# A change to a kernel

A Trainium2 kernel in raw Bass for eight cores. Each change is traced through the code before it is run; then its result is given, and at the end why.

## The inputs

The reference program's inputs, by name, type and shape, before any split over the cores:

~~~text
dense_ctx: float32 [512, 16]
ids: int32 [512, 39]
tbl_0: float32 [125000, 16]
tbl_1: float32 [1000, 16]
tbl_2: float32 [125000, 16]
tbl_3: float32 [125000, 16]
tbl_4: float32 [125000, 16]
tbl_5: float32 [125000, 16]
tbl_6: float32 [1250, 16]
tbl_7: float32 [1250, 16]
tbl_8: float32 [12500, 16]
tbl_9: float32 [1250, 16]
tbl_10: float32 [1000, 16]
tbl_11: float32 [12500, 16]
tbl_12: float32 [125000, 16]
tbl_13: float32 [125000, 16]
tbl_14: float32 [1000, 16]
tbl_15: float32 [1250, 16]
tbl_16: float32 [12500, 16]
tbl_17: float32 [1000, 16]
tbl_18: float32 [125000, 16]
tbl_19: float32 [12500, 16]
tbl_20: float32 [125000, 16]
tbl_21: float32 [125000, 16]
tbl_22: float32 [125000, 16]
tbl_23: float32 [125000, 16]
tbl_24: float32 [1000, 16]
tbl_25: float32 [125000, 16]
tbl_26: float32 [1000, 16]
tbl_27: float32 [12500, 16]
tbl_28: float32 [125000, 16]
tbl_29: float32 [12500, 16]
tbl_30: float32 [1250, 16]
tbl_31: float32 [1250, 16]
tbl_32: float32 [1000, 16]
tbl_33: float32 [1250, 16]
tbl_34: float32 [1250, 16]
tbl_35: float32 [12500, 16]
tbl_36: float32 [1250, 16]
tbl_37: float32 [12500, 16]
tbl_38: float32 [1250, 16]
W_top1: float32 [400, 512]
b_top1: float32 [512]
W_top2: float32 [512, 256]
b_top2: float32 [256]
W_top3: float32 [256, 1]
L0_rec_W0: float32 [128, 1521]
L0_rec_b0: float32 [128]
L0_rec_W1: float32 [128, 4992]
L0_rec_b1: float32 [128]
L0_rec_W2: float32 [128, 4992]
L0_rec_b2: float32 [128]
~~~

## The kernel

This version passes the check below.

~~~python
from contextlib import ExitStack
import numpy as np
import concourse.bass as bass
from concourse import mybir
ALU = mybir.AluOpType
ACT = mybir.ActivationFunctionType
AX_X = mybir.AxisListType.X
F32 = mybir.dt.float32
F32R = mybir.dt.float32r
I32 = mybir.dt.int32
CORES = 8
P = 128
BANK = 512
BATCH, F, D = 512, 39, 16
H = 128
B = BATCH // CORES
TILE_B = P // D
TILES = B // TILE_B
SINGLES = 2
GATHERS = 3
GATHER_F = F // GATHERS
ROWS = TILE_B * GATHER_F
NGATHER = TILES * GATHERS
SPREAD_GROUPS = [(2, 5), (5, TILES)]
def spread_group_of(t):
    return [a <= t < b for a, b in SPREAD_GROUPS].index(True)
NDELTA = (F + 1) // 2
PAIRS = NDELTA * F
CHUNK_DELTAS = P // F
PAIR_ROWS = CHUNK_DELTAS * F
PAIR_CHUNKS = -(-NDELTA // CHUNK_DELTAS)
PAD_PAIRS = PAIR_CHUNKS * PAIR_ROWS
QUAD_PARTS = [[(0, 2), (2, 4), (4, PAIR_CHUNKS)], [(0, 4), (4, PAIR_CHUNKS)]]
WRAPPED = F + NDELTA - 1
WRAPPED_ROWS = F + PAIR_CHUNKS * CHUNK_DELTAS - 1
WRAPPED_F = WRAPPED_ROWS - F - GATHER_F
JC = BANK // H
CHUNKS = -(-F // JC)
FIELDS = [list(range(c * JC, min(F, c * JC + JC))) for c in range(CHUNKS)]
VBANKS = 5
V_AT, SIDE_AT, QUAD_AT = [2, 3, 0, 1, 6], 4, [7, 5]
LAST_G2_AT, STRIPS = 2, 4
STRIP_B = TILE_B // STRIPS
STRIP = P // STRIPS
ACT_CHUNKS = [[1, 3, 5, 7, 9]] + [[2, 5, 8]] * 2 + [[1, 4, 6, 8]] * 4 + [[0, 2, 4]]
DVE_CHUNKS = [[c for c in range(CHUNKS) if c not in a] for a in ACT_CHUNKS]
NPROD = max(len(a) for a in ACT_CHUNKS)
G2_FIRST = 12
G2_FIELDS = [(0, G2_FIRST), (G2_FIRST, F + 1)]
FE = F + 1
K_TOP = 3
N1, N2 = 512, 256
M1, M2 = N1 // P, N2 // P
WIDE = 96
QUARTER = 32
QUARTERS = P // QUARTER
HALF_B = QUARTER
HALF_T = HALF_B // TILE_B
COL_B0, COL_B2, COL_BT1 = 0, 1, 2
COL_BT2 = COL_BT1 + M1
COL_WT3 = COL_BT2 + M2
NCOLS = COL_WT3 + M2
CONST_IDENT, CONST_TILE = 0, P
CONST_BSEL = CONST_TILE + TILE_B
CONST_JSEL = CONST_BSEL + TILE_B
CONST_FOLD = CONST_JSEL + GATHER_F
NCONST = CONST_FOLD + HALF_B
X0_AT = (PAIR_CHUNKS - QUAD_PARTS[1][0][1]) * P
SIDE_X1, SIDE_G2 = 0, P
SPREAD_EMB_AT = 0
PAIR_PRODUCTS_AT = 3
TURN_AT = 4
TURN_OUT_AT = 5
FORM_AT = {(0, 1): 1, (1, 0): 2, (2, 0): 3, (2, 7): 4, (3, 5): 5, (4, 3): 6, (5, 3): 7}
FIRST_AT = {(1, 1): 2, (2, 1): 3, (2, 8): 4, (3, 6): 5, (4, 4): 6, (5, 4): 7}
PRODUCTS_AT = {(1, 2): 2, (2, 2): 3, (2, 9): 4, (3, 8): 5, (4, 6): 6, (5, 6): 7}
G2_AT = {(2, 1): 0, (3, 1): 1, (4, 1): 2, (4, 9): 3, (5, 9): 4, (6, 9): 5, (7, 7): 6}
Z1_AT = 5
W2_AT = {6: (0, 2), 7: (4, 6, 8)}
LAYER0_FROM = [6, 5, 5] + [2] * (TILES - 3)
LAYER0_PARTS = [range(0, 3), range(3, 5), range(5, 7)]
SPREAD_IN = {3: 0, 6: 1}
Z3_TILE, Z3_AT = 6, 4
W1_AHEAD = [2] * 4 + [4] * (CHUNKS - 4)
LO_FIRST = 4
B1_AT = 4
WARM = [16, 4, 1, 0]
GATHER_STEPS = [9, 13, 17, 21, NGATHER]
def parts_done(t, n):
    return sum(len(QUAD_PARTS[u]) for u in range(t)) + n
def x0_done(t):
    return 2 * min(t, SINGLES) + max(t - SINGLES, 0) + 1
def dve_chunk(t, c):
    return c in DVE_CHUNKS[t]
def sums_done(t, c):
    before = sum(len(FIELDS[x]) for u in range(t) for x in DVE_CHUNKS[u])
    return before + sum(len(FIELDS[x]) for x in DVE_CHUNKS[t] if x <= c)
def muls_done(t, k):
    before = sum(len(FIELDS[x]) for u in range(t) for x in ACT_CHUNKS[u])
    return before + sum(len(FIELDS[x]) for x in ACT_CHUNKS[t][:k + 1])
def partials_done(t, i):
    return sum(len(ACT_CHUNKS[u]) + 1 for u in range(t)) + i
def build_program():
    return bass.Bass("TRN2", target_bir_lowering=False)
def bass_dlrm(nc, table, index, consts, cols, w0, b1, w1, w2, dense, wt1_h, wt1_d, wt2_h, y):
    ctx = ExitStack()
    with ctx:
        def sb(name, shape, dt=F32):
            return ctx.enter_context(nc.sbuf_tensor(name, shape, dt))
        def sem(name):
            return ctx.enter_context(nc.semaphore(name))
        index_raw = sb("index_raw", [ROWS, 2, NGATHER], I32)
        row_of = sb("row_of", [ROWS, NGATHER], I32)
        const_sb = sb("const_sb", [P, NCONST])
        col_sb = sb("col_sb", [P, NCOLS])
        ident = const_sb[:, CONST_IDENT:CONST_IDENT + P]
        tile_mask = const_sb[:, CONST_TILE:CONST_TILE + TILE_B]
        sample_mask = const_sb[0:ROWS, CONST_BSEL:CONST_BSEL + TILE_B]
        parts_fold = const_sb[:, CONST_FOLD:CONST_FOLD + HALF_B]
        field_select = const_sb[0:ROWS, CONST_JSEL:CONST_JSEL + GATHER_F]
        b1_row = sb("b1_row", [P, H])
        emb = sb("emb", [ROWS, NGATHER, D])
        emb_spread = sb("emb_spread", [ROWS, SINGLES, GATHERS, TILE_B, D])
        x0 = sb("x0", [P, TILES, WRAPPED])
        spread = sb("spread", [P, TILES, TILE_B, FE])
        quad_t = sb("quad_t", [P, 2, PAD_PAIRS])
        quad = sb("quad", [PAIR_ROWS, 2, PAIR_CHUNKS * P])
        w0_raw = sb("w0_raw", [PAIR_ROWS, 2, PAIR_CHUNKS * H])
        x0_rows = nc.dram_tensor("x0_rows", (TILES - SINGLES, WRAPPED_ROWS, P), F32, kind="Internal").ap()
        pair_second = w0_raw
        choose = sb("choose", [F, CHUNK_DELTAS, F])
        w0_sum = sb("w0_sum", [PAIR_ROWS, PAIR_CHUNKS * H])
        w_raw = sb("w_raw", [P, F * H])
        w1_hi = sb("w1_hi", [P, F * H], F32R)
        w1_lo = sb("w1_lo", [P, F * H], F32R)
        w2_sb = sb("w2_sb", [P, F * H])
        x1_hi = sb("x1_hi", [P, TILES, P], F32R)
        x1_lo = sb("x1_lo", [P, TILES, P], F32R)
        acc = sb("acc", [P, 2, 2 * H])
        prod = sb("prod", [P, 2, NPROD, JC * H])
        partial = sb("partial", [P, 2, JC * H])
        x2 = sb("x2", [P, 2, H])
        g2_flat = sb("g2_flat", [P, F * B + WIDE])
        g2_sb = g2_flat[:, 0:FE * B].rearrange("p (j b) -> p j b", b=B)
        z2 = g2_flat[:, F * B:F * B + WIDE]
        b0_x16 = sb("b0_x16", [P, 1])
        b2_x16 = sb("b2_x16", [P, 1])
        z1_raw = sb("z1_raw", [P, B])
        z1 = sb("z1", [P, WIDE])
        z3_parts = sb("z3_parts", [P, 2, H])
        z3 = sb("z3", [P, WIDE])
        dense_sb = sb("dense_sb", [D, WIDE])
        wt1 = sb("wt1", [P, K_TOP, N1])
        wt1_dense = sb("wt1_dense", [D, N1])
        wt2 = sb("wt2", [P, M1, N2])
        h1 = sb("h1", [P, M1, WIDE])
        h2 = sb("h2", [P, M2, WIDE])
        y_row = sb("y_row", [1, B])
        ps = ctx.enter_context(nc.psum_tensor("ps", [P, 8, BANK], F32))
        side = ps[:, SIDE_AT, :]
        quad_ps = [ps[:, at, :] for at in QUAD_AT]
        def v(g):
            return ps[:, V_AT[g % VBANKS], :]
        x0_ps = quad_ps[1][:, X0_AT:X0_AT + F]
        def quad_part_ps(t, a, b):
            half = QUAD_PARTS[1][0][1]
            if t == 0 and a < QUAD_PARTS[0][0][1]:
                return v(1)[0:PAIR_ROWS, a * P:b * P]
            if a < half:
                return quad_ps[0][0:PAIR_ROWS, a * P:b * P]
            return quad_ps[1][0:PAIR_ROWS, (a - half) * P:(b - half) * P]
        idle_ps = v(0)[:, 0:P]
        pair_first = quad_ps[1][0:PAIR_ROWS, 0:P]
        x1_ps = [side[:, SIDE_X1:SIDE_X1 + P] if t < SINGLES else quad_ps[0][:, 0:P] for t in range(TILES)]
        g2_ps = side[:, SIDE_G2:SIDE_G2 + TILE_B * FE]
        g2_last_ps = ps[:, LAST_G2_AT:LAST_G2_AT + STRIPS, 0:STRIP_B * FE]
        h1_ps = [(quad_ps[0] if c < M1 // 2 else v(2))[:, (c % 2) * WIDE:(c % 2 + 1) * WIDE] for c in range(M1)]
        z3_parts_ps = [quad_ps[1][:, 0:H], v(3)[:, 0:H]]
        z3_ps = [quad_ps[1][:, H:H + HALF_B], v(3)[:, H:H + HALF_B]]
        h2_ps = [v(4)[:, 0:WIDE], side[:, 0:WIDE]]
        y_ps = quad_ps[1][0:1, 0:WIDE]
        s_index, s_const, s_cols, s_b1, s_w0 = (sem(n) for n in ("s_index", "s_const", "s_cols", "s_b1", "s_w0"))
        s_w1 = [sem(f"s_w1_{c}") for c in range(CHUNKS)]
        s_w2 = sem("s_w2")
        s_top, s_out = sem("s_top"), sem("s_out")
        s_field = [[sem(f"s_field{t}_{n}") for n in range(GATHERS)] for t in range(SINGLES)]
        s_gathered = [sem(f"s_gathered{t}") for t in range(SINGLES, TILES)]
        s_x0_rows = [sem(f"s_x0_rows{t}") for t in range(SINGLES, TILES)]
        s_pairs = [sem(f"s_pairs{t}") for t in range(SINGLES, TILES)]
        s_row_of = sem("s_row_of")
        s_ready = sem("s_ready")
        s_zeros = sem("s_zeros")
        s_w0_sum = sem("s_w0_sum")
        s_w1_hi, s_w1_lo = sem("s_w1_hi"), sem("s_w1_lo")
        s_scaled = sem("s_scaled")
        s_emb_spread = sem("s_emb_spread")
        s_x0_ps = sem("s_x0_ps")
        s_x0 = sem("s_x0")
        s_spread = sem("s_spread")
        s_spread_group = sem("s_spread_group")
        s_quad_t = sem("s_quad_t")
        s_quad_ps = sem("s_quad_ps")
        s_quad = sem("s_quad")
        s_quad_rows = sem("s_quad_rows")
        s_first = sem("s_first")
        s_choose = sem("s_choose")
        s_x1_ps = sem("s_x1_ps")
        s_x1_hi, s_x1_lo = sem("s_x1_hi"), sem("s_x1_lo")
        s_z1 = sem("s_z1")
        s_v = sem("s_v")
        s_sum = sem("s_sum")
        s_mul = sem("s_mul")
        s_partial = sem("s_partial")
        s_x2 = sem("s_x2")
        s_g2_ps = sem("s_g2_ps")
        s_g2 = sem("s_g2")
        s_g2_last = sem("s_g2_last")
        s_z1_full = sem("s_z1_full")
        s_z3_parts_ps, s_z3_parts = sem("s_z3_parts_ps"), sem("s_z3_parts")
        s_z3_ps, s_z3 = sem("s_z3_ps"), sem("s_z3")
        s_h1_ps, s_h2_ps, s_y_ps = sem("s_h1_ps"), sem("s_h2_ps"), sem("s_y_ps")
        s_h1_act, s_h1_dve, s_h2_act, s_h2_dve = (sem(n) for n in ("s_h1_act", "s_h1_dve", "s_h2_act", "s_h2_dve"))
        s_y = sem("s_y")
        def chunk_cols(c):
            return slice(FIELDS[c][0] * H, (FIELDS[c][-1] + 1) * H)
        block = ctx.enter_context(nc.Block())
        @block.sync
        def _(sp):
            sp.dma_start(index_raw[:, :, :], index).then_inc(s_index, 16)
            sp.dma_start(const_sb[:, :], consts).then_inc(s_const, 16)
            sp.dma_start(w0_raw[:, :, :], w0).then_inc(s_w0, 16)
            sp.dma_start(col_sb[:, :], cols).then_inc(s_cols, 16)
            for c in range(CHUNKS):
                if c >= W1_AHEAD[c]:
                    sp.wait_ge(s_w1[c - W1_AHEAD[c]], 16)
                if c == B1_AT:
                    sp.dma_start(b1_row[:, :], b1.broadcast_to([P, H])).then_inc(s_b1, 16)
                sp.dma_start(w_raw[:, chunk_cols(c)], w1[:, chunk_cols(c)]).then_inc(s_w1[c], 16)
            def lay_w2(c):
                a, b = FIELDS[c][0] * H, (FIELDS[c + 1][-1] + 1) * H
                sp.dma_start(w2_sb[:, a:b], w2[:, a:b]).then_inc(s_w2, 16)
            def lay_rows(t):
                g = t * GATHERS
                sp.wait_ge(s_gathered[t - SINGLES], 16 * GATHERS)
                sp.dma_start(x0_rows[t - SINGLES, 0:F, :].rearrange("(g f) (b d) -> (f b) g d", g=GATHERS, d=D),
                             emb[:, g:g + GATHERS, :]).then_inc(s_x0_rows[t - SINGLES], 16)
                for at, one, n in ((F, g, GATHER_F), (F + GATHER_F, g + 1, WRAPPED_F)):
                    sp.dma_start(x0_rows[t - SINGLES, at:at + n, :].rearrange("f (b d) -> (f b) d", d=D),
                                 emb[0:n * TILE_B, one, :]).then_inc(s_x0_rows[t - SINGLES], 16)
            def lay_pairs(t):
                rows = x0_rows[t - SINGLES, :, :]
                sp.wait_ge(s_x0_rows[t - SINGLES], 48)
                if t - 2 >= SINGLES:
                    sp.wait_ge(s_quad_rows, t - 1 - SINGLES)
                else:
                    sp.wait_ge(s_w0_sum, 1)
                for e in range(CHUNK_DELTAS):
                    second = bass.AP(tensor=rows.tensor, offset=rows.offset + e * P,
                                     ap=[[P, F], [CHUNK_DELTAS * P, PAIR_CHUNKS], [1, P]])
                    sp.dma_start(pair_second[e * F:(e + 1) * F, t % 2, :].rearrange("j (c p) -> j c p", p=P),
                                 second).then_inc(s_pairs[t - SINGLES], 16)
            for t in range(SINGLES, TILES):
                lay_rows(t)
                lay_pairs(t)
                for c in W2_AT.get(t, ()):
                    lay_w2(c)
            sp.wait_ge(s_zeros, 1)
            sp.dma_start(dense_sb[:, 0:B], dense).then_inc(s_top, 16)
            sp.dma_start(wt1_dense[:, :], wt1_d).then_inc(s_top, 16)
            sp.dma_start(wt1[:, :, :], wt1_h).then_inc(s_top, 16)
            sp.dma_start(wt2[:, :, :], wt2_h).then_inc(s_top, 16)
            sp.wait_ge(s_y, 1)
            sp.dma_start(y, y_row[:, :]).then_inc(s_out, 16)
            sp.wait_ge(s_out, 16)
        @block.gpsimd
        def _(pool):
            def gather(g):
                t, n = divmod(g, GATHERS)
                nc.gpsimd.indirect_dma_start(
                    emb[:, g, :], None, table, bass.IndirectOffsetOnAxis(row_of[:, g:g + 1], 0)).then_inc(
                        s_field[t][n] if t < SINGLES else s_gathered[t - SINGLES], 16)
            def spread_x0(t):
                pool.wait_ge(s_x0, x0_done(t))
                pool.wait_ge(s_ready, 1)
                nc.gpsimd.tensor_tensor(
                    spread[:, t, :, 0:F], tile_mask.unsqueeze(2).broadcast_to([P, TILE_B, F]),
                    x0[:, t, 0:F].unsqueeze(1).broadcast_to([P, TILE_B, F]), ALU.mult).then_inc(s_spread, 1)
            def sum_products(t, gathers):
                into, last = partial[:, t % 2, :], len(ACT_CHUNKS[t]) - 1
                gathers = list(gathers)
                for k in range(1, last + 1):
                    w = len(FIELDS[ACT_CHUNKS[t][k]]) * H
                    if k > 1:
                        pool.wait_ge(s_partial, partials_done(t, k - 1))
                    elif t >= 2:
                        pool.wait_ge(s_x2, t - 1)
                    pool.wait_ge(s_mul, muls_done(t, k))
                    nc.gpsimd.tensor_tensor(into[:, 0:w], prod[:, t % 2, 0, 0:w] if k == 1 else into[:, 0:w],
                                            prod[:, t % 2, k, 0:w], ALU.add).then_inc(s_partial, 1)
                    if gathers:
                        gather(gathers.pop(0))
                pool.wait_ge(s_partial, partials_done(t, last))
                nc.gpsimd.tensor_tensor(into[:, 0:2 * H], into[:, 0:2 * H], into[:, 2 * H:4 * H],
                                        ALU.add).then_inc(s_partial, 1)
                for g in gathers:
                    gather(g)
            def finish_x2(t):
                into = partial[:, t % 2, :]
                pool.wait_ge(s_partial, partials_done(t, len(ACT_CHUNKS[t])))
                if t < TILES - 1:
                    pool.wait_ge(s_sum, sums_done(t, CHUNKS))
                    nc.gpsimd.tensor_tensor(into[:, 0:2 * H], into[:, 0:2 * H], acc[:, t % 2, :],
                                            ALU.add).then_inc(s_partial, 1)
                    pool.wait_ge(s_partial, partials_done(t + 1, 0))
                if t >= 2:
                    pool.wait_ge(s_g2_ps, t - 1)
                nc.gpsimd.tensor_tensor(x2[:, t % 2, :], into[:, 0:H], into[:, H:2 * H], ALU.add).then_inc(s_x2, 1)
            for one in (z1, z2, z3, dense_sb):
                nc.gpsimd.memset(one[:, B:WIDE], 0.0)
            for several in (h1, h2):
                ins = nc.gpsimd.memset(several[:, :, B:WIDE], 0.0)
            ins.then_inc(s_zeros, 1)
            pool.wait_ge(s_index, 16)
            nc.gpsimd.tensor_tensor(row_of[:, :], index_raw[:, 0, :], index_raw[:, 1, :], ALU.add).then_inc(s_row_of, 1)
            pool.wait_ge(s_row_of, 1)
            for g in range(GATHER_STEPS[0]):
                if g == SINGLES * GATHERS:
                    pool.wait_ge(s_x1_ps, 1)
                gather(g)
            pool.wait_ge(s_const, 16)
            for t in range(TILES):
                if t < SINGLES:
                    spread_x0(t)
                sum_products(t, range(GATHER_STEPS[t], GATHER_STEPS[t + 1]) if t < len(GATHER_STEPS) - 1 else ())
                finish_x2(t)
        @block.scalar
        def _(act):
            def w1_high(c):
                act.wait_ge(s_w1[c], 16)
                nc.scalar.activation(w1_hi[:, chunk_cols(c)], w_raw[:, chunk_cols(c)], ACT.Copy).then_inc(s_w1_hi, 1)
            def copy_x0(t):
                act.wait_ge(s_x0_ps, t + 1)
                nc.scalar.activation(x0[:, t, 0:F], x0_ps, ACT.Copy).then_inc(s_x0, 1)
                if t < SINGLES:
                    nc.scalar.activation(x0[:, t, F:WRAPPED], x0_ps[:, 0:WRAPPED - F], ACT.Copy).then_inc(s_x0, 1)
            def spread_part(group, n):
                a, b = SPREAD_GROUPS[group]
                if n == 0:
                    act.wait_ge(s_ready, 1)
                    act.wait_ge(s_x0, x0_done(b - 1))
                nc.scalar.activation(spread[:, a:b, n, 0:F], x0[:, a:b, 0:F], ACT.Copy,
                                     scale=tile_mask[:, n:n + 1]).then_inc(s_spread_group, 1)
            def copy_quad(t):
                for part, (a, b) in enumerate(QUAD_PARTS[t]):
                    act.wait_ge(s_quad_ps, parts_done(t, part + 1))
                    nc.scalar.activation(quad[:, t % 2, a * P:b * P], quad_part_ps(t, a, b), ACT.Copy).then_inc(s_quad, 1)
            def x1_high(t):
                if t == 0:
                    act.wait_ge(s_cols, 16)
                act.wait_ge(s_x1_ps, t + 1)
                nc.scalar.activation(x1_hi[:, t, :], x1_ps[t], ACT.Identity,
                                     bias=col_sb[:, COL_B0:COL_B0 + 1]).then_inc(s_x1_hi, 1)
            def products(t, c):
                k = ACT_CHUNKS[t].index(c)
                act.wait_ge(s_v, t * CHUNKS + c + 1)
                if t >= 2 and k == 0:
                    act.wait_ge(s_x2, t - 1)
                for x, j in enumerate(FIELDS[c]):
                    nc.scalar.activation(prod[:, t % 2, k, x * H:(x + 1) * H],
                                         v(t * CHUNKS + c)[:, x * H:(x + 1) * H],
                                         ACT.Copy, scale=x0[:, t, j:j + 1]).then_inc(s_mul, 1)
            def g2_out(t):
                act.wait_ge(s_g2_ps, t + 1)
                nc.scalar.activation(g2_sb[:, :, t * TILE_B:(t + 1) * TILE_B],
                                     g2_ps.rearrange("p (b j) -> p j b", b=TILE_B), ACT.Copy).then_inc(s_g2, 1)
            def z3_out(half):
                act.wait_ge(s_z3_parts_ps, half + 1)
                nc.scalar.activation(z3_parts[:, half, :], z3_parts_ps[half], ACT.Copy).then_inc(s_z3_parts, 1)
            def z3_full(half):
                act.wait_ge(s_z3_ps, half + 1)
                nc.scalar.activation(z3[:, half * HALF_B:(half + 1) * HALF_B], z3_ps[half], ACT.Identity,
                                     bias=b2_x16[:, 0:1]).then_inc(s_z3, 1)
            act.wait_ge(s_const, 16)
            nc.scalar.activation(choose[:, :, :], ident[0:F, 0:F].unsqueeze(1).broadcast_to([F, CHUNK_DELTAS, F]),
                                 ACT.Copy).then_inc(s_choose, 1)
            for c in range(2):
                w1_high(c)
            copy_x0(0)
            w1_high(2)
            copy_quad(0)
            w1_high(3)
            x1_high(0)
            nc.scalar.mul(b0_x16[:, :], col_sb[:, COL_B0:COL_B0 + 1], float(D)).then_inc(s_scaled, 1)
            nc.scalar.mul(b2_x16[:, :], col_sb[:, COL_B2:COL_B2 + 1], float(D)).then_inc(s_scaled, 1)
            for t in range(TILES):
                for c in range(CHUNKS):
                    if t == 0 and c + LO_FIRST < CHUNKS:
                        w1_high(c + LO_FIRST)
                    if c == TURN_OUT_AT and t + 1 < SINGLES:
                        copy_quad(t + 1)
                    if t in SPREAD_IN and c < TILE_B:
                        spread_part(SPREAD_IN[t], c)
                    if (t, c - 1) in FORM_AT:
                        copy_x0(FORM_AT[t, c - 1])
                    if c == LAYER0_FROM[t] + len(LAYER0_PARTS) and t + 1 < TILES:
                        x1_high(t + 1)
                    if not dve_chunk(t, c):
                        products(t, c)
                    if (t, c) in G2_AT:
                        g2_out(G2_AT[t, c])
                    if (t, c) == (Z3_TILE, 7):
                        z3_out(0)
                    if (t, c) == (Z3_TILE, 9):
                        z3_full(0)
                    if (t, c) == (TILES - 1, Z1_AT):
                        act.wait_ge(s_z1, TILES)
                        act.wait_ge(s_scaled, 2)
                        nc.scalar.activation(z1[:, 0:B], z1_raw[:, :], ACT.Identity,
                                             bias=b0_x16[:, 0:1]).then_inc(s_z1_full, 1)
            z3_out(1)
            z3_full(1)
            act.wait_ge(s_h1_ps, 1)
            for c in range(M1 // 2):
                nc.scalar.activation(h1[:, c, 0:B], h1_ps[c][:, 0:B], ACT.Relu,
                                     bias=col_sb[:, COL_BT1 + c:COL_BT1 + c + 1]).then_inc(s_h1_act, 1)
            act.wait_ge(s_h2_ps, 1)
            nc.scalar.activation(h2[:, 0, 0:B], h2_ps[0][:, 0:B], ACT.Relu, bias=col_sb[:, COL_BT2:COL_BT2 + 1]).then_inc(s_h2_act, 1)
            act.wait_ge(s_y_ps, 1)
            nc.scalar.activation(y_row[:, :], y_ps[:, 0:B], ACT.Copy).then_inc(s_y, 1)
        @block.vector
        def _(dve):
            def w1_low(c):
                dve.wait_ge(s_w1_hi, c + 1)
                nc.vector.tensor_tensor(w1_lo[:, chunk_cols(c)], w_raw[:, chunk_cols(c)], w1_hi[:, chunk_cols(c)].bitcast(F32),
                                        ALU.subtract).then_inc(s_w1_lo, 1)
            def spread_emb(t):
                if t == 0:
                    dve.wait_ge(s_const, 16)
                for n in range(GATHERS):
                    dve.wait_ge(s_field[t][n], 16)
                    nc.vector.tensor_tensor(
                        emb_spread[:, t, n, :, :],
                        emb[0:ROWS, t * GATHERS + n, :].unsqueeze(1).broadcast_to([ROWS, TILE_B, D]),
                        sample_mask.unsqueeze(2).broadcast_to([ROWS, TILE_B, D]), ALU.mult).then_inc(s_emb_spread, 1)
            def pair_products(t):
                dve.wait_ge(s_x0, x0_done(t) + 1)
                one = x0[:, t, 0:F]
                for part in QUAD_PARTS[t]:
                    a, b = part[0] * CHUNK_DELTAS, min(part[1] * CHUNK_DELTAS, NDELTA)
                    shifted = bass.AP(tensor=one.tensor, offset=one.offset + a, ap=[one.ap[0], [1, b - a], [1, F]])
                    nc.vector.tensor_tensor(
                        quad_t[:, t % 2, a * F:b * F].rearrange("p (e j) -> p e j", j=F),
                        one.unsqueeze(1).broadcast_to([P, b - a, F]), shifted, ALU.mult).then_inc(s_quad_t, 1)
            def row_products(t):
                dve.wait_ge(s_pairs[t - SINGLES], 16 * CHUNK_DELTAS)
                dve.wait_ge(s_first, t - SINGLES + 1)
                dve.wait_ge(s_x1_ps, t - 1)
                nc.vector.tensor_tensor(
                    quad[:, t % 2, :].rearrange("q (c p) -> q c p", p=P),
                    pair_second[:, t % 2, :].rearrange("q (c p) -> q c p", p=P),
                    pair_first.unsqueeze(1).broadcast_to([PAIR_ROWS, PAIR_CHUNKS, P]),
                    ALU.mult).then_inc(s_quad_rows, 1)
            def x1_low(t):
                dve.wait_ge(s_x1_hi, t + 1)
                nc.vector.scalar_tensor_tensor(out=x1_lo[:, t, :], in0=x1_ps[t], scalar=col_sb[:, COL_B0:COL_B0 + 1],
                                               in1=x1_hi[:, t, :].bitcast(F32), op0=ALU.add,
                                               op1=ALU.subtract).then_inc(s_x1_lo, 1)
                nc.vector.tensor_reduce(z1_raw[:, t * TILE_B:(t + 1) * TILE_B],
                                        x1_ps[t].rearrange("p (b d) -> p b d", d=D), AX_X, ALU.add).then_inc(s_z1, 1)
            def sums(t, c):
                done = sums_done(t, c) - len(FIELDS[c])
                k = done - sums_done(t, -1)
                dve.wait_ge(s_v, t * CHUNKS + c + 1)
                if t == 0 and k == 0:
                    dve.wait_ge(s_b1, 16)
                if k == 0 and t >= 2:
                    dve.wait_ge(s_x2, t - 1)
                for x, j in enumerate(FIELDS[c]):
                    into = acc[:, t % 2, (k % 2) * H:(k % 2) * H + H]
                    term = v(t * CHUNKS + c)[:, x * H:(x + 1) * H]
                    weight = x0[:, t, j:j + 1]
                    if k >= 2:
                        dve.wait_ge(s_sum, done - 1)
                    if k == 1:
                        nc.vector.tensor_scalar(into, term, weight, None, ALU.mult).then_inc(s_sum, 1)
                    else:
                        nc.vector.scalar_tensor_tensor(out=into, in0=term, scalar=weight,
                                                       in1=b1_row[:, :] if k == 0 else into,
                                                       op0=ALU.mult, op1=ALU.add).then_inc(s_sum, 1)
                    k += 1
                    done += 1
            for slot in range(2):
                nc.vector.memset(quad_t[:, slot, PAIRS:PAD_PAIRS], 0.0)
            dve.wait_ge(s_const, 16)
            nc.vector.tensor_copy(spread[:, :, :, F], tile_mask.unsqueeze(1).broadcast_to([P, TILES, TILE_B])).then_inc(s_ready, 1)
            dve.wait_ge(s_w0, 16)
            nc.vector.tensor_tensor(w0_sum[:, :], w0_raw[:, 0, :], w0_raw[:, 1, :], ALU.add).then_inc(s_w0_sum, 1)
            w1_low(0)
            spread_emb(0)
            w1_low(1)
            pair_products(0)
            w1_low(2)
            w1_low(3)
            x1_low(0)
            for t in range(TILES):
                for c in range(CHUNKS):
                    if t == 0 and c + LO_FIRST < CHUNKS:
                        w1_low(c + LO_FIRST)
                    if c == SPREAD_EMB_AT and t + 1 < SINGLES:
                        spread_emb(t + 1)
                    if c == PAIR_PRODUCTS_AT and t + 1 < SINGLES:
                        pair_products(t + 1)
                    if dve_chunk(t, c):
                        sums(t, c)
                    if c == LAYER0_FROM[t] + len(LAYER0_PARTS) and t + 1 < TILES:
                        x1_low(t + 1)
                    if (t, c) in PRODUCTS_AT:
                        row_products(PRODUCTS_AT[t, c])
            t = TILES - 1
            dve.wait_ge(s_g2_ps, TILES)
            for n, (a, b) in enumerate(G2_FIELDS):
                nc.vector.tensor_copy(
                    g2_sb[:, a:b, t * TILE_B:(t + 1) * TILE_B].rearrange("p j (s b) -> p s j b", b=STRIP_B),
                    g2_last_ps.rearrange("p s (b j) -> p s j b", b=STRIP_B)[:, :, a:b, :]).then_inc(s_g2_last, 1)
            dve.wait_ge(s_h1_ps, 2)
            for c in range(M1 // 2, M1):
                nc.vector.tensor_scalar(h1[:, c, 0:B], h1_ps[c][:, 0:B], col_sb[:, COL_BT1 + c:COL_BT1 + c + 1], 0.0,
                                        ALU.add, ALU.max).then_inc(s_h1_dve, 1)
            dve.wait_ge(s_h2_ps, 2)
            nc.vector.tensor_scalar(h2[:, 1, 0:B], h2_ps[1][:, 0:B], col_sb[:, COL_BT2 + 1:COL_BT2 + 2], 0.0,
                                    ALU.add, ALU.max).then_inc(s_h2_dve, 1)
        @block.tensor
        def _(pe):
            def form_x0(t):
                if t >= SINGLES:
                    pe.wait_ge(s_quad, parts_done(SINGLES, 0))
                    pe.wait_ge(s_x0, x0_done(t) - 1)
                    if t > SINGLES:
                        pe.wait_ge(s_quad_rows, t - SINGLES)
                elif t > 0:
                    pe.wait_ge(s_quad, parts_done(t, 0))
                if t < SINGLES:
                    for n in range(GATHERS):
                        pe.wait_ge(s_emb_spread, t * GATHERS + n + 1)
                        ins = nc.tensor.matmul(x0_ps[:, n * GATHER_F:(n + 1) * GATHER_F],
                                               emb_spread[:, t, n, :, :].rearrange("r b d -> r (b d)"), field_select,
                                               start=True, stop=True)
                else:
                    pe.wait_ge(s_pairs[t - SINGLES], 16 * CHUNK_DELTAS)
                    ins = nc.tensor.transpose(x0_ps, pair_second[0:F, t % 2, 0:P], ident[0:F, 0:F])
                ins.then_inc(s_x0_ps, 1)
            def form_first(t):
                pe.wait_ge(s_choose, 1)
                pe.wait_ge(s_x0, x0_done(t))
                if t > SINGLES:
                    pe.wait_ge(s_quad_rows, t - SINGLES)
                nc.tensor.matmul(pair_first, choose[:, :, :].rearrange("r e j -> r (e j)"),
                                 pair_second[0:F, t % 2, 0:P], start=True, stop=True).then_inc(s_first, 1)
            def turn_pairs(t):
                if t > 0:
                    pe.wait_ge(s_quad, parts_done(t, 0))
                    pe.wait_ge(s_x0, x0_done(t) + 1)
                for part, (a, b) in enumerate(QUAD_PARTS[t]):
                    pe.wait_ge(s_quad_t, parts_done(t, part + 1))
                    for c in range(a, b):
                        ins = nc.tensor.transpose(quad_part_ps(t, c, c + 1),
                                                  quad_t[:, t % 2, c * PAIR_ROWS:(c + 1) * PAIR_ROWS], ident)
                    ins.then_inc(s_quad_ps, 1)
            def layer0(t, chunks):
                if t == 0:
                    pe.wait_ge(s_w0_sum, 1)
                elif chunks[0] == 0:
                    if t == SINGLES:
                        pe.wait_ge(s_quad, parts_done(SINGLES, 0))
                    else:
                        pe.wait_ge(s_z1, t)
                for c in chunks:
                    if t < SINGLES:
                        pe.wait_ge(s_quad, parts_done(t, [c < b for a, b in QUAD_PARTS[t]].index(True) + 1))
                    else:
                        pe.wait_ge(s_quad_rows, t - SINGLES + 1)
                    ins = nc.tensor.matmul(x1_ps[t], w0_sum[:, c * H:(c + 1) * H], quad[:, t % 2, c * P:(c + 1) * P],
                                           start=(c == 0), stop=(c == PAIR_CHUNKS - 1))
                if chunks[-1] == PAIR_CHUNKS - 1:
                    ins.then_inc(s_x1_ps, 1)
            def layer1(t, c):
                g = t * CHUNKS + c
                if c == 0:
                    pe.wait_ge(s_x1_hi, t + 1)
                if t == 0:
                    pe.wait_ge(s_w1_lo, c + 1)
                if g >= VBANKS:
                    u, e = divmod(g - VBANKS, CHUNKS)
                    if dve_chunk(u, e):
                        pe.wait_ge(s_sum, sums_done(u, e))
                    else:
                        pe.wait_ge(s_mul, muls_done(u, ACT_CHUNKS[u].index(e)))
                out = v(g)[:, 0:len(FIELDS[c]) * H]
                nc.tensor.matmul(out, x1_hi[:, t, :], w1_hi[:, chunk_cols(c)], start=True, stop=False)
                nc.tensor.matmul(out, x1_hi[:, t, :], w1_lo[:, chunk_cols(c)], start=False, stop=False)
                if c == 0:
                    pe.wait_ge(s_x1_lo, t + 1)
                nc.tensor.matmul(out, x1_lo[:, t, :], w1_hi[:, chunk_cols(c)], start=False, stop=True).then_inc(s_v, 1)
            def form_g2(t):
                if t < SINGLES:
                    pe.wait_ge(s_spread, t + 1)
                else:
                    pe.wait_ge(s_spread_group, TILE_B * (spread_group_of(t) + 1))
                if t == 0:
                    pe.wait_ge(s_z1, SINGLES)
                else:
                    pe.wait_ge(s_g2, t)
                pe.wait_ge(s_x2, t + 1)
                nc.tensor.matmul(g2_ps, x2[:, t % 2, :], spread[:, t, :, :].rearrange("p b j -> p (b j)"),
                                 start=True, stop=True).then_inc(s_g2_ps, 1)
            def last_g2(term, first=False, last=False):
                t = TILES - 1
                for n in range(STRIPS):
                    rows = slice(n * STRIP, (n + 1) * STRIP)
                    ins = nc.tensor.matmul(
                        g2_last_ps[:, n, :], term[rows, :],
                        spread[rows, t, n * STRIP_B:(n + 1) * STRIP_B, :].rearrange("p b j -> p (b j)"),
                        start=first, stop=last)
                return ins
            def z3_terms(half, fields):
                for j in fields:
                    q = j % QUARTERS
                    ins = nc.tensor.matmul(z3_parts_ps[half][q * QUARTER:(q + 1) * QUARTER, :],
                                           g2_sb[:, j, half * HALF_B:(half + 1) * HALF_B], w2_sb[:, j * H:(j + 1) * H],
                                           start=(j < QUARTERS), stop=(j >= F - QUARTERS))
                if fields[-1] == F - 1:
                    ins.then_inc(s_z3_parts_ps, 1)
            def fold_z3(half):
                pe.wait_ge(s_z3_parts, half + 1)
                nc.tensor.matmul(z3_ps[half], z3_parts[:, half, :], parts_fold, start=True, stop=True).then_inc(s_z3_ps, 1)
            def keep_warm(n):
                for _ in range(n):
                    nc.tensor.matmul(idle_ps, ident, ident, start=True, stop=True)
            pe.wait_ge(s_const, 16)
            keep_warm(WARM[0])
            form_x0(0)
            keep_warm(WARM[1])
            turn_pairs(0)
            keep_warm(WARM[2])
            layer0(0, range(PAIR_CHUNKS))
            keep_warm(WARM[3])
            for t in range(TILES):
                for c in range(CHUNKS):
                    layer1(t, c)
                    if c == TURN_AT and t + 1 < SINGLES:
                        turn_pairs(t + 1)
                    if 0 <= c - LAYER0_FROM[t] < len(LAYER0_PARTS) and t + 1 < TILES:
                        layer0(t + 1, LAYER0_PARTS[c - LAYER0_FROM[t]])
                    if (t, c) in FORM_AT:
                        form_x0(FORM_AT[t, c])
                    if (t, c) in FIRST_AT:
                        form_first(FIRST_AT[t, c])
                    if (t, c) == (Z3_TILE, Z3_AT):
                        pe.wait_ge(s_w2, 16 * (CHUNKS // 2))
                        pe.wait_ge(s_g2, HALF_T)
                        pe.wait_ge(s_quad_rows, TILES - SINGLES)
                        z3_terms(0, range(F))
                    if (t, c) == (Z3_TILE, 8):
                        fold_z3(0)
                    if (t, c) in G2_AT:
                        form_g2(G2_AT[t, c])
            def add_z2(chunks):
                for c in chunks:
                    nc.tensor.matmul(h1_ps[c], wt1[:, 1, c * P:(c + 1) * P], z2[:, :], start=False, stop=False,
                                     skip_group_check=True)
            pe.wait_ge(s_zeros, 1)
            pe.wait_ge(s_z1_full, 1)
            pe.wait_ge(s_top, 64)
            pe.wait_ge(s_z3, 1)
            def add_dense(chunks):
                for c in chunks:
                    nc.tensor.matmul(h1_ps[c], wt1_dense[:, c * P:(c + 1) * P], dense_sb[:, :], start=False, stop=False,
                                     skip_group_check=True)
            def add_z1(chunks):
                for c in chunks:
                    nc.tensor.matmul(h1_ps[c], wt1[:, 0, c * P:(c + 1) * P], z1[:, :], start=(c % 2 == 0), stop=False,
                                     skip_group_check=True)
            add_z1(range(M1 // 2))
            add_dense(range(M1 // 2))
            pe.wait_ge(s_sum, sums_done(TILES - 1, 7))
            add_z1(range(M1 // 2, M1))
            t, added = TILES - 1, sums_done(TILES - 1, CHUNKS)
            last_half = (added - sums_done(t, -1) - 1) % 2
            pe.wait_ge(s_spread_group, TILE_B * len(SPREAD_GROUPS))
            pe.wait_ge(s_g2, TILES - 1)
            pe.wait_ge(s_mul, muls_done(t, len(ACT_CHUNKS[t]) - 1))
            pe.wait_ge(s_sum, added - 1)
            last_g2(acc[:, t % 2, (1 - last_half) * H:(2 - last_half) * H], first=True)
            pe.wait_ge(s_x2, TILES)
            last_g2(x2[:, t % 2, :])
            pe.wait_ge(s_sum, added)
            last_g2(acc[:, t % 2, last_half * H:(last_half + 1) * H], last=True).then_inc(s_g2_ps, 1)
            add_dense(range(M1 // 2, M1))
            pe.wait_ge(s_g2, TILES - 1)
            for n, (a, b) in enumerate(G2_FIELDS):
                pe.wait_ge(s_g2_last, n + 1)
                z3_terms(1, range(a, min(b, F)))
            add_z2(range(M1 // 2))
            fold_z3(1)
            add_z2(range(M1 // 2, M1))
            pe.wait_ge(s_z3, 2)
            for c in range(M1):
                ins = nc.tensor.matmul(h1_ps[c], wt1[:, 2, c * P:(c + 1) * P], z3[:, :], start=False, stop=True,
                                       skip_group_check=True)
                if c % 2 == 1:
                    ins.then_inc(s_h1_ps, 1)
            for c in range(M2):
                for k in range(M1):
                    if c == 0 and k < M1 // 2:
                        pe.wait_ge(s_h1_act, k + 1)
                    elif c == 0:
                        pe.wait_ge(s_h1_dve, k - M1 // 2 + 1)
                    ins = nc.tensor.matmul(h2_ps[c], wt2[:, k, c * P:(c + 1) * P], h1[:, k, :], start=(k == 0),
                                           stop=(k == M1 - 1))
                ins.then_inc(s_h2_ps, 1)
            for k in range(M2):
                pe.wait_ge(s_h2_dve if k else s_h2_act, 1)
                ins = nc.tensor.matmul(y_ps, col_sb[:, COL_WT3 + k:COL_WT3 + k + 1], h2[:, k, :], start=(k == 0),
                                       stop=(k == M2 - 1))
            ins.then_inc(s_y_ps, 1)
def constants():
    out = np.zeros((P, NCONST), np.float32)
    out[:, CONST_IDENT:CONST_IDENT + P] = np.eye(P, dtype=np.float32)
    for p in range(P):
        out[p, CONST_TILE + p // D] = 1.0
        out[p, CONST_FOLD + p % HALF_B] = 1.0
    for r in range(ROWS):
        out[r, CONST_BSEL + r % TILE_B] = 1.0
        out[r, CONST_JSEL + r // TILE_B] = 1.0
    return out
def gather_layout(fields):
    parts = fields.reshape(TILES, TILE_B, GATHERS, GATHER_F)
    return np.ascontiguousarray(parts.transpose(3, 1, 0, 2).reshape(ROWS, NGATHER))
def pair_layout(w):
    rows = np.zeros((PAD_PAIRS, H), np.float32)
    for q in range(PAIRS):
        delta, j = divmod(q, F)
        rows[q] = w[:, j, (j + delta) % F]
    return rows.reshape(PAIR_CHUNKS, PAIR_ROWS, H).transpose(1, 0, 2).reshape(PAIR_ROWS, PAIR_CHUNKS * H)
def columns(a):
    return np.asarray(a).reshape(-1, P).T
def kernel(**inputs):
    from concourse.bass_utils import run_bass_kernel_spmd as run
    nc = build_program()
    maps = [{} for _ in range(CORES)]
    def given(name, each):
        each = [np.ascontiguousarray(a) for a in each]
        for c in range(CORES):
            maps[c][f"in_{name}_dram"] = each[c % len(each)]
        return nc.dram_tensor(f"in_{name}_dram", each[0].shape, mybir.dt.from_np(each[0].dtype), kind="ExternalInput").ap()
    tables = [np.asarray(inputs[f"tbl_{j}"]) for j in range(F)]
    starts = np.cumsum([0] + [len(a) for a in tables[:-1]]).astype(np.int32)
    ids = np.asarray(inputs["ids"]).reshape(CORES, B, F)
    first_rows = gather_layout(np.broadcast_to(starts, (B, F)))
    index = [np.stack([gather_layout(ids[c]), first_rows], axis=1) for c in range(CORES)]
    w0 = np.asarray(inputs["L0_rec_W0"]).reshape(H, F, F)
    w0_turned = pair_layout(w0.transpose(0, 2, 1))
    w0_turned = w0_turned.copy()
    for q in range(F):
        w0_turned[q % PAIR_ROWS, (q // PAIR_ROWS) * H:(q // PAIR_ROWS + 1) * H] = 0.0
    w0_both = np.stack([pair_layout(w0), w0_turned], axis=1)
    w1 = np.asarray(inputs["L0_rec_W1"]).reshape(H, F, H).transpose(2, 1, 0).reshape(H, F * H)
    w2 = np.asarray(inputs["L0_rec_W2"]).reshape(H, F, H).transpose(2, 1, 0).reshape(H, F * H)
    cols = np.concatenate([columns(inputs[k]) for k in ("L0_rec_b0", "L0_rec_b2", "b_top1", "b_top2", "W_top3")], axis=1)
    dense = np.asarray(inputs["dense_ctx"]).reshape(CORES, B, D).transpose(0, 2, 1)
    wt1 = np.asarray(inputs["W_top1"])
    wt2 = np.asarray(inputs["W_top2"])
    y = nc.dram_tensor("out_y_dram", (1, B), F32, kind="ExternalOutput").ap()
    bass_dlrm(
        nc, given("table", [np.concatenate(tables, axis=0)]), given("index", index), given("consts", [constants()]),
        given("cols", [cols]), given("w0", [w0_both]), given("b1", [np.asarray(inputs["L0_rec_b1"]).reshape(1, H)]),
        given("w1", [w1]), given("w2", [w2]), given("dense", list(dense)),
        given("wt1", [wt1[:K_TOP * P].reshape(K_TOP, P, N1).transpose(1, 0, 2)]), given("wt1_dense", [wt1[K_TOP * P:]]),
        given("wt2", [wt2.reshape(M1, P, N2).transpose(1, 0, 2)]), y)
    r = run(nc, maps, core_ids=list(range(CORES)))
    return np.concatenate([r.results[c]["out_y_dram"] for c in range(CORES)], axis=0).reshape(BATCH, 1)
~~~

## The check

Each version is built for the chip and then run in the instruction-level simulator with its race detector on. The run must end, and the outputs must be finite and agree with the reference within bounds. A version can fail by a data race, a semaphore race, a deadlock, NaN or inf, wrong values, a read of memory that it has not written, or a refusal by the build. The simulator fills memory that was never written with NaN and refuses most reads of bytes that still belong to an earlier tile. The race detector takes semaphore waits and drains, with what follows from them, as order. Queue order serves between TensorE's matmuls and transposes, except in the row-tile case below; on another engine it does not order a compute instruction's write after an earlier compute instruction's read, whatever the distance. It also counts as data races, when nothing orders them, two engines on one PSUM bank and 32-partition quadrant, reads included; two matmuls from different row tiles of one tiling mode into one bank and quadrant; and two Pool instructions in which different Q7 cores both read or both write the same 16 partitions, the cores being counted from each operand's start partition. A wait on an engine's compute instruction covers its earlier compute instructions. Most reads of SBUF or PSUM bytes last written under another tensor's name are refused, padding included.

## Change 1, to the kernel above

~~~diff
--- before.py
+++ after.py
@@ -71,21 +71,21 @@
 PAIR_PRODUCTS_AT = 3
 TURN_AT = 4
 TURN_OUT_AT = 5
-FORM_AT = {(0, 1): 1, (1, 0): 2, (2, 0): 3, (2, 7): 4, (3, 5): 5, (4, 3): 6, (5, 3): 7}
-FIRST_AT = {(1, 1): 2, (2, 1): 3, (2, 8): 4, (3, 6): 5, (4, 4): 6, (5, 4): 7}
-PRODUCTS_AT = {(1, 2): 2, (2, 2): 3, (2, 9): 4, (3, 8): 5, (4, 6): 6, (5, 6): 7}
-G2_AT = {(2, 1): 0, (3, 1): 1, (4, 1): 2, (4, 9): 3, (5, 9): 4, (6, 9): 5, (7, 7): 6}
+FORM_AT = {(0, 1): 1, (1, 0): 2, (2, 0): 3, (3, 0): 4, (4, 0): 5, (5, 0): 6, (5, 6): 7}
+PRODUCTS_AT = {(1, 2): 2, (2, 1): 3, (3, 1): 4, (4, 1): 5, (5, 1): 6, (5, 7): 7}
+G2_AT = {(2, 1): 0, (3, 1): 1, (4, 1): 2, (4, 9): 3, (5, 9): 4, (7, 1): 5, (7, 7): 6}
 Z1_AT = 5
 W2_AT = {6: (0, 2), 7: (4, 6, 8)}
-LAYER0_FROM = [6, 5, 5] + [2] * (TILES - 3)
+LAYER0_FROM = [6, 5] + [4] * (TILES - 2)
 LAYER0_PARTS = [range(0, 3), range(3, 5), range(5, 7)]
-SPREAD_IN = {3: 0, 6: 1}
+SPREAD_IN = {3: (0, 2), 6: (1, 0)}
 Z3_TILE, Z3_AT = 6, 4
 W1_AHEAD = [2] * 4 + [4] * (CHUNKS - 4)
 LO_FIRST = 4
 B1_AT = 4
 WARM = [16, 4, 1, 0]
-GATHER_STEPS = [9, 13, 17, 21, NGATHER]
+GATHERS_HELD = 12
+GATHER_STEPS = [15, 15, 18, 21, NGATHER]
 def parts_done(t, n):
     return sum(len(QUAD_PARTS[u]) for u in range(t)) + n
 def x0_done(t):
@@ -128,7 +128,7 @@
         w0_raw = sb("w0_raw", [PAIR_ROWS, 2, PAIR_CHUNKS * H])
         x0_rows = nc.dram_tensor("x0_rows", (TILES - SINGLES, WRAPPED_ROWS, P), F32, kind="Internal").ap()
         pair_second = w0_raw
-        choose = sb("choose", [F, CHUNK_DELTAS, F])
+        choose = sb("choose", [PAIR_ROWS, CHUNK_DELTAS, F])
         w0_sum = sb("w0_sum", [PAIR_ROWS, PAIR_CHUNKS * H])
         w_raw = sb("w_raw", [P, F * H])
         w1_hi = sb("w1_hi", [P, F * H], F32R)
@@ -323,7 +323,7 @@
             pool.wait_ge(s_index, 16)
             nc.gpsimd.tensor_tensor(row_of[:, :], index_raw[:, 0, :], index_raw[:, 1, :], ALU.add).then_inc(s_row_of, 1)
             pool.wait_ge(s_row_of, 1)
-            for g in range(GATHER_STEPS[0]):
+            for g in range(GATHERS_HELD):
                 if g == SINGLES * GATHERS:
                     pool.wait_ge(s_x1_ps, 1)
                 gather(g)
@@ -331,6 +331,9 @@
             for t in range(TILES):
                 if t < SINGLES:
                     spread_x0(t)
+                if t == 0:
+                    for g in range(GATHERS_HELD, GATHER_STEPS[0]):
+                        gather(g)
                 sum_products(t, range(GATHER_STEPS[t], GATHER_STEPS[t + 1]) if t < len(GATHER_STEPS) - 1 else ())
                 finish_x2(t)
         @block.scalar
@@ -381,7 +384,8 @@
                 nc.scalar.activation(z3[:, half * HALF_B:(half + 1) * HALF_B], z3_ps[half], ACT.Identity,
                                      bias=b2_x16[:, 0:1]).then_inc(s_z3, 1)
             act.wait_ge(s_const, 16)
-            nc.scalar.activation(choose[:, :, :], ident[0:F, 0:F].unsqueeze(1).broadcast_to([F, CHUNK_DELTAS, F]),
+            nc.scalar.activation(choose[:, :, :],
+                                 ident[0:PAIR_ROWS, 0:F].unsqueeze(1).broadcast_to([PAIR_ROWS, CHUNK_DELTAS, F]),
                                  ACT.Copy).then_inc(s_choose, 1)
             for c in range(2):
                 w1_high(c)
@@ -398,8 +402,8 @@
                         w1_high(c + LO_FIRST)
                     if c == TURN_OUT_AT and t + 1 < SINGLES:
                         copy_quad(t + 1)
-                    if t in SPREAD_IN and c < TILE_B:
-                        spread_part(SPREAD_IN[t], c)
+                    if t in SPREAD_IN and 0 <= c - SPREAD_IN[t][1] < TILE_B:
+                        spread_part(SPREAD_IN[t][0], c - SPREAD_IN[t][1])
                     if (t, c - 1) in FORM_AT:
                         copy_x0(FORM_AT[t, c - 1])
                     if c == LAYER0_FROM[t] + len(LAYER0_PARTS) and t + 1 < TILES:
@@ -454,6 +458,7 @@
             def row_products(t):
                 dve.wait_ge(s_pairs[t - SINGLES], 16 * CHUNK_DELTAS)
                 dve.wait_ge(s_first, t - SINGLES + 1)
+                dve.wait_ge(s_x0, x0_done(t))
                 dve.wait_ge(s_x1_ps, t - 1)
                 nc.vector.tensor_tensor(
                     quad[:, t % 2, :].rearrange("q (c p) -> q c p", p=P),
@@ -547,15 +552,12 @@
                                                start=True, stop=True)
                 else:
                     pe.wait_ge(s_pairs[t - SINGLES], 16 * CHUNK_DELTAS)
-                    ins = nc.tensor.transpose(x0_ps, pair_second[0:F, t % 2, 0:P], ident[0:F, 0:F])
+                    ins = nc.tensor.matmul(x0_ps, pair_second[:, t % 2, 0:P], ident[0:PAIR_ROWS, 0:F], start=True, stop=True)
                 ins.then_inc(s_x0_ps, 1)
             def form_first(t):
                 pe.wait_ge(s_choose, 1)
-                pe.wait_ge(s_x0, x0_done(t))
-                if t > SINGLES:
-                    pe.wait_ge(s_quad_rows, t - SINGLES)
                 nc.tensor.matmul(pair_first, choose[:, :, :].rearrange("r e j -> r (e j)"),
-                                 pair_second[0:F, t % 2, 0:P], start=True, stop=True).then_inc(s_first, 1)
+                                 pair_second[:, t % 2, 0:P], start=True, stop=True).then_inc(s_first, 1)
             def turn_pairs(t):
                 if t > 0:
                     pe.wait_ge(s_quad, parts_done(t, 0))
@@ -653,8 +655,8 @@
                         layer0(t + 1, LAYER0_PARTS[c - LAYER0_FROM[t]])
                     if (t, c) in FORM_AT:
                         form_x0(FORM_AT[t, c])
-                    if (t, c) in FIRST_AT:
-                        form_first(FIRST_AT[t, c])
+                        if FORM_AT[t, c] >= SINGLES:
+                            form_first(FORM_AT[t, c])
                     if (t, c) == (Z3_TILE, Z3_AT):
                         pe.wait_ge(s_w2, 16 * (CHUNKS // 2))
                         pe.wait_ge(s_g2, HALF_T)
~~~

### Trace

1. Hunks, in order.
- Constants: new FORM_AT, PRODUCTS_AT, G2_AT and LAYER0_FROM; FIRST_AT is gone; SPREAD_IN becomes (group, first chunk); GATHERS_HELD = 12 and a new GATHER_STEPS.
- `choose` grows from 39 to 117 partitions, still 3*39 fp32 per partition.
- Pool: 12 gathers before `s_const`; gathers 12..14 after `spread_x0(0)`.
- ACT: `choose` is filled from `ident[0:117, 0:39]`; spread parts are shifted by SPREAD_IN's second entry.
- DVE: `row_products` gains a wait on `s_x0`.
- PE: `form_x0` for t >= 2 becomes a K=117 matmul; `form_first` loses its waits on `s_x0` and `s_quad_rows` and contracts over 117 rows.
- PE loop: `form_first` follows `form_x0` directly.

2. Sizes: F=39, TILES=8, SINGLES=2, CHUNKS=10, CHUNK_DELTAS=3, PAIR_ROWS=117, PAIR_CHUNKS=7. `choose` keeps its bytes per partition, so SBUF use does not grow.

3. Operands of the new matmuls. `x0_ps` is [128, 39], `pair_second[:, t % 2, 0:P]` is [117, 128] and `ident[0:PAIR_ROWS, 0:F]` is [117, 39]. Column j of ident is one only at row j, so rows 39..116 add zeros and the product is the transpose of rows 0..38. `pair_first` is [117, 128] from choose [117, 117] and [117, 128]; row e*39+j picks row j. Shapes and values are right.

4. Are rows 39..116 of `pair_second` written before the read? `lay_pairs` issues three DMAs, one per e, on rows e*39..e*39+38, each adding 16. `form_x0` waits `16 * CHUNK_DELTAS` = 48, the full count, and `form_first` comes later on PE. The bytes belong to `w0_raw` under that one name. This closes.

5. Is `choose` complete? ACT writes it once after `s_const`; `form_first` waits `s_choose` >= 1. This closes.

6. The removed `s_quad_rows` wait: does `form_first(t)` overwrite `pair_first` before DVE has read tile t-1's? For t > 2 the preceding `form_x0` waits `s_quad_rows` >= t-2, which is row_products(t-1) done. PE waits in order, so this closes. For t = 2, `form_x0` waits `s_quad` >= 5, the last copy_quad out of bank 5.

7. The removed `s_x0` wait. `form_x0(t)` writes `x0_ps = quad_ps[1][:, X0_AT:X0_AT + F]`. QUAD_AT[1] = 5 and X0_AT = (7-4)*128 = 384, so this is bank 5, columns 384..422, partitions 0..127. It increments `s_x0_ps`. `form_first(t)` writes `pair_first = quad_ps[1][0:PAIR_ROWS, 0:P]`: bank 5, columns 0..127, partitions 0..116, all four quadrants.
ACT's `copy_x0(t)` waits only `s_x0_ps` >= t+1 and reads `x0_ps`, also bank 5 and all four quadrants. Does anything put that read before or after `form_first`?

8. First trip, t = 2. FORM_AT has (1, 0): 2, so PE runs layer1(1, 0), form_x0(2) and form_first(2). The only wait between the last two is `s_choose` >= 1, met long before. ACT at (1, 1) tests (1, 0) in FORM_AT and runs copy_x0(2) as soon as `s_x0_ps` reaches 3. That increment belongs to the form_x0 matmul, which precedes form_first; a wait on it covers only that matmul and earlier ones. In the other direction, PE has no wait on `s_x0` between form_x0 and form_first. So neither side is ordered.

9. Could an earlier ACT wait cover form_first(2)? Since ACT_CHUNKS[1] = [2, 5, 8], ACT's preceding work is from tile 0: products of chunk 9 and earlier, waiting `s_v` <= 10, plus nothing at (1, 0). Those name PE instructions earlier than form_first(2). None covers it.
Different columns do not help: the Trainium skill's PSUM page says that two engines on one bank and quadrant collide whatever the address within it, and that the rule is to guard by bank. The check counts this as a data race.

10. Middle and last trips: (3, 0): 4 has ACT copy_x0(4) at (3, 1), and (5, 6): 7 has copy_x0(7) at (5, 7). The pattern is the same, with one `s_x0_ps` wait on ACT and none on PE. Six tiles have the overlap. In time also, form_first is queued right behind form_x0, so the matmul is in flight just as the copy is released.

11. The added `dve.wait_ge(s_x0, x0_done(t))` puts DVE's read of `pair_first` after ACT's read of `x0_ps`. x0_done(2) = 5, and tiles 0 and 1 give 4 increments, so copy_x0(2) is the fifth. It separates DVE from ACT and leaves PE against ACT open.

12. Gathers and deadlock. Tile 4 needs gathers 12..14, issued after spread_x0(0), which waits `s_x0` >= 1 and `s_ready`; both come early. Gathers 15..17 go with sum_products(1), 18..20 with tile 2, 21..23 with tile 3. Forms 5, 6 and 7 are at (4, 0), (5, 0) and (5, 6), each later than its gathers' pool step. No cycle shows.

13. Layer 0. For t >= 2 LAYER0_FROM is 4, so parts run at c = 4, 5, 6 and x1 work at c = 7. layer0(6) during tile 5 needs row_products(6), placed at (5, 1); layer0(7) needs row_products(7) at (5, 7). row_products(7) waits `s_x1_ps` >= 6, that is layer0(5), done in tile 4. This closes.

14. Spread and g2. Group 0 runs at tile 3, c = 2..9, after copy_x0(4) at c = 1. form_g2(2) at (4, 1) waits 8 parts. Group 1 runs at tile 6, c = 0..7; form_g2(5) at (7, 1) waits 16. finish_x2(7) waits `s_g2_ps` >= 6, given by form_g2(5). z3_terms(0) at (6, 4) waits `s_g2` >= 4, given by g2_out(3) at (4, 9). No deadlock shows.

15. The schedule terminates and the values are right, but form_first writes bank 5 with nothing ordering it against copy_x0's read of that bank, from tile 2 on. That is unordered on every schedule and is the first fault expected: a data race through a PSUM bank conflict.

Verdict before the run: it fails with a data race (chance of passing: 4 in 100).

### Result

The version failed with a data race.

~~~text
PsumBankConflict: PSUM bank conflict (core 0): Activation READ(ps) and the earlier PE WRITE(ps) both use PSUM bank 5, partitions 0-31, and nothing orders them: the earlier instruction is PE instruction #90 and engine Activation is only synchronized with PE instructions through #89.
Prior Instruction I-1287 :  PE Matmult out=[dt.float32@ps_set+2560:[[4096, 117], [1, 128]]] in=[dt.float32@w0_raw_set:[[1792, 117], [1, 128]], dt.float32@choose_set:[[117, 117], [1, 117]]] start_tensor_calc=True stop_tensor_calc=True tile_size=(128, 128) tile_position=(0, 0)  update:S[s_first]++1
Current Instruction I-398 : ACT Activation out=[dt.float32@x0_set+116:[[464, 128], [1, 39]]] in=[dt.float32@ps_set+2944:[[4096, 128], [1, 39]], 0, 1, 0] func=ActivationFunctionType.Copy  update:S[s_x0]++1
~~~

## Trying a fix

Steps 7 to 9 found this fault. PE #90 is `form_first(2)` writing bank 5; the Activation read is `copy_x0(2)`, synchronized only through #89, `form_x0(2)`. A wait on `s_first` in `copy_x0` supplies order for all six tiles and keeps PE's two matmuls adjacent.

~~~diff
--- before.py
+++ after.py
@@ -344,4 +344,6 @@
             def copy_x0(t):
                 act.wait_ge(s_x0_ps, t + 1)
+                if t >= SINGLES:
+                    act.wait_ge(s_first, t - SINGLES + 1)
                 nc.scalar.activation(x0[:, t, 0:F], x0_ps, ACT.Copy).then_inc(s_x0, 1)
                 if t < SINGLES:
~~~

`copy_x0(t)` now follows `form_first(t)`, and the `s_x0` wait in `row_products` keeps DVE behind that copy; the next `form_x0` waits for `s_quad_rows`. `start=True` in `form_first` clears bits, not columns 384 to 422. `form_first` waits only for `s_choose`, set at the start, so no cycle arises. The remaining risk is a second fault in the moved spread, gather or layer 0 work; tracing its counts shows none, so a pass is likely. Chance of passing: 90 in 100.

The patched version passed the check.

The patched version passed, so the simulator accepts all six copies as ordered; it was not run on a chip. The patch cures the fault: `copy_x0` now reads bank 5 after `form_first` has written it. It gives up only the overlap of copy and matmul, which was the conflict. Restoring the `s_x0` wait in `form_first` would be another place to mend, but would make PE wait for the copy between its two matmuls.

## Why change 1 failed

The deciding rule is in the stated check, and the PSUM page of the Trainium skill gives it too: two engines on one bank and quadrant need an order, reads included, whatever the columns. Before the change, `pe.wait_ge(s_x0, x0_done(t))` in `form_first` put ACT's read before the PE write.

A chip can be harmed too: the same page says that overlapping accesses raise `PSUM_COLLISION` and colliding reads return wrong data (not run).

The trace in hindsight. The forecast of a data race was right. Step 8 decided it: `s_x0_ps` covers PE through the `form_x0` matmul, and PE has no wait on `s_x0` between that matmul and `form_first`. The run stopped at tile 2, the trip that step 8 worked; the same conflict for tiles 3 to 7 was not reported separately. The patched version, with one wait added, passes, which also bears out in the simulator what steps 4, 6 and 12 to 14 closed: the rows read, the reuse of `pair_first`, the gather order and the absence of deadlock.

To carry over. When a change drops a wait so that a second matmul may follow the first at once, check whether both outputs share a PSUM bank and quadrant: a reader on another engine that waits only for the first matmul is then unordered with the second, even at disjoint columns, unless another wait holds the second matmul behind the read.
